# A change to a kernel

A Trainium2 kernel in raw Bass. Each change is traced through the code before it is run; then its result is given, and at the end why.

## The inputs

The reference program's inputs, by name, type and shape:

~~~text
x: float32 [625, 768]
src: int32 [10625]
dst: int32 [10625]
edge_type_3: int32 [10625]
edge_type_34: int32 [10625]
node_type_3: int32 [625]
L0_gnn_W_rel: float32 [34, 768, 768]
L0_gnn_W_root: float32 [768, 768]
L0_gnn_b_rgcn: float32 [768]
L0_gnn_W_gcn: float32 [768, 768]
L0_gnn_b_gcn: float32 [768]
L1_gnn_W1: float32 [768, 768]
L1_gnn_b1: float32 [768]
L1_gnn_W2: float32 [768, 768]
L1_gnn_b2: float32 [768]
L2_gnn_node_emb: float32 [3, 128]
L2_gnn_w_rel1: float32 [3, 896, 896]
L2_gnn_w_root1: float32 [896, 896]
L2_gnn_b1: float32 [896]
L2_gnn_w_rel2: float32 [3, 896, 768]
L2_gnn_w_root2: float32 [896, 768]
L2_gnn_b2: float32 [768]
L2_gnn_w_rel3: float32 [3, 768, 768]
L2_gnn_w_root3: float32 [768, 768]
L2_gnn_b3: float32 [768]
L3_gnn_W: float32 [768, 768]
L3_gnn_b: float32 [768]
~~~

## The kernel

This version passes the check below. Parts that the changes do not touch are left out, as marked.

~~~python
from collections import namedtuple
from contextlib import ExitStack
import concourse.bass as bass
from concourse import mybir
ALU = mybir.AluOpType
ACT = mybir.ActivationFunctionType
AX_X = mybir.AxisListType.X
F32 = mybir.dt.float32
F32R = mybir.dt.float32r
F16 = mybir.dt.float16
I32 = mybir.dt.int32
U16 = mybir.dt.uint16
N = 625
NT = 5
NP = N // NT
NPC = NP + 1
NC = NT * NPC
BANK = 512
PART = (NC // 4 * 2 + 2, NC - NC // 4 * 2 - 2)
LEFT = BANK - PART[0]
# ... lines 21 to 23 left out
EP = 125
EC = E // EP
SLOT = 128
LOT = 6
UNIT = 3
UNIT_COLS = UNIT * SLOT
# ... lines 30 to 49 left out
def row_statistics(v, stats, x, k):
    half = x.shape[2] // 2
# ... lines 52 to 54 left out
def row_scales(v, then, dve, inverted, rooted, count, moments, stats, var, rstd, tmp, tiles):
    at = slice(tiles[0], tiles[-1] + 1)
# ... lines 57 to 61 left out
    dve.wait_ge(rooted, count)
    newton_rsqrt(v, then, rstd[:, at], var[:, at], tmp[:, at])
def load_rows(nc, block, sem, source, h, parts, dinv, adj_all, a, ones_f, ones):
# ... lines 65 to 76 left out
    def _(sp):
        rows = source.rearrange("(k p) f -> p k f", p=NP)
        for f in range(fc):
            for part in (slice(0, 112), slice(112, NP)):
                sp.dma_start(chunk(h[part], f), chunk(rows[part], f)).then_inc(loaded[f], 16)
    @block.gpsimd
    def _(pool):
        nc.gpsimd.memset(ones_f[:], 1.0).then_inc(ones_ready, 1)
        pool.wait_ge(ones_ready, 1)
        nc.gpsimd.tensor_copy(ones[:], ones_f[:]).then_inc(ones_ready, 1)
# ... lines 87 to 95 left out
    def _(dve):
# ... lines 97 to 102 left out
        for f in range(fc):
# ... lines 104 to 106 left out
            v.tensor_tensor(chunk(h_lo, f), chunk(h, f), chunk(h_hi, f).bitcast(F32), ALU.subtract).then_inc(split, 1)
# ... lines 108 to 112 left out
def layer_buffers(nc, tag, ctx, width, out_width, mean, relations):
    fc = width // 128
    made = {}
    def sb(name, shape, dt):
        made[name] = ctx.enter_context(nc.sbuf_tensor(f"{tag}_{name}", shape, dt))
    if mean:
        sb("a_raw", [NP, NT, NC], U16)
        sb("ones", [NP, 2], F32R)
# ... lines 121 to 133 left out
    made["ps_g"] = ctx.enter_context(nc.psum_tensor(f"{tag}_ps_g", [128, 2, 2 * BANK], F32))
# ... lines 135 to 138 left out
def layer(nc, block, sem, buffers, index, before, tag, h, parts, a, width, out_width, bias, w_rel, relations,
# ... lines 140 to 143 left out
    half = out_width // 2
# ... lines 145 to 151 left out
    if mean:
        a_raw, ones, inv_rows = (buffers[name] for name in ("a_raw", "ones", "inv_rows"))
# ... lines 154 to 188 left out
    def _(sp):
# ... lines 190 to 203 left out
        if mean:
            with sp.Fori(0, relations) as r:
                sp.wait_ge(a_ready, r + 1)
                sp.dma_start(a_raw[:].rearrange("p k (a c) -> p (k a) c", a=2),
                             adj[bass.ds(r * NT, NT)].rearrange("k a p c -> p (k a) c")).then_inc(a_loaded, 16)
# ... lines 209 to 217 left out
    def _(act):
# ... lines 219 to 223 left out
        def chunk(s, f, to, source, uses, which, k):
            weights(s, f, uses)
            act.wait_ge(which, k)
            nc.scalar.copy(to, source).then_inc(g_hi_ready, 1)
# ... lines 228 to 265 left out
    def _(dve):
        v = nc.vector
        chain = [0]
        def then(ins):
            chain[0] += 1
            ins.then_inc(step, 1)
            dve.wait_ge(step, chain[0])
        def w_low(s, f):
            dve.wait_ge(w_hi_ready, s * fc + f + 1)
            v.tensor_tensor(w_lo[:, f, :], w_raw[:, f % ring, :], w_hi[:, f, :].bitcast(F32),
                            ALU.subtract).then_inc(w_ready, 1)
        def g_low(s, f, source, only=lambda cols: cols):
            dve.wait_ge(g_hi_ready, s * fc + f + 1)
            v.tensor_tensor(only(g_lo[:, f, :]), only(source), only(g_hi[:, f, :].bitcast(F32)),
                            ALU.subtract).then_inc(g_ready, 1)
        def take(s, first, last, relation=None):
            for d in range(NT):
                dve.wait_ge(o_summed, s * NT + d + 1)
                ps = ps_o[0:NP, d % 2, :, 0:half]
                to = (x if into_x else h)[:, d, 0:out_width].rearrange("p (a o) -> p a o", a=2)
# ... lines 286 to 290 left out
                v.scalar_tensor_tensor(to, ps, by, base, ALU.mult, ALU.add).then_inc(o_taken, 1)
# ... lines 292 to 294 left out
        def finish(d):
            rows = h[:, d, 0:out_width]
            if x is None:
                if relu:
# ... lines 299 to 301 left out
                    v.tensor_tensor(h_lo[:, d, 0:out_width], rows, h_hi[:, d, 0:out_width].bitcast(F32),
                                    ALU.subtract).then_inc(rows_split, 1)
# ... lines 304 to 331 left out
        def lower_parts(group):
            for d in group:
                dve.wait_ge(hi_ready, d + 1)
                v.scalar_tensor_tensor(h_lo[:, d, 0:out_width], h[:, d, 0:out_width], 0.0,
                                       h_hi[:, d, 0:out_width].bitcast(F32), ALU.max, ALU.subtract).then_inc(rows_split, 1)
# ... lines 337 to 376 left out
    def _(pe):
        t = nc.tensor
        def products(s):
            for d in range(NT):
# ... lines 381 to 384 left out
                for a_half in range(2):
                    cols = slice(a_half * half, (a_half + 1) * half)
                    for f in range(fc):
# ... lines 388 to 394 left out
                        mm = t.matmul(out, g_lo[:, f, rows], w_hi[:, f, cols], start=False, stop=(f == fc - 1))
                mm.then_inc(o_summed, 1)
        def wait_rows(k):
            pe.wait_ge(rows_split_before, k + 1)
        def over_edges(s):
            for f in range(fc):
# ... lines 401 to 407 left out
                for k in range(NT):
                    if not mean and f == 0 and index > 0:
                        wait_rows(k)
                    for part, rows in enumerate((h_hi, h_lo)):
                        for p in range(2):
                            at, cols = (LEFT, slice(0, PART[0])) if p == 0 else (BANK, slice(PART[0], NC))
                            mm = t.matmul(ps_g[:, buf, at:at + PART[p]], rows[:, k, f * 128:(f + 1) * 128],
                                          a[:, k, cols], start=(k == 0 and part == 0),
                                          stop=(k == NT - 1 and part == 1))
                mm.then_inc(g_summed, 1)
        if root:
            for f in range(fc):
                if f >= 2:
                    pe.wait_ge(g_ready, f - 1)
                for d in range(NT):
# ... lines 423 to 425 left out
                    mm = t.transpose(ps_g[:, f % 2, at:at + NP], h[:, d, f * 128:(f + 1) * 128], ident[0:NP, 0:NP])
                mm.then_inc(g_summed, 1)
            products(0)
        if mean:
            with pe.Fori(0, relations) as r:
                pe.wait_ge(a_ready, r + 2)
                if count_rows:
                    pe.wait_ge(g_ready, step_of(r) * fc)
                    for d in range(NT):
                        for k in range(NT):
                            mm = t.matmul(ps_g[0:NP, 1, 2 * d:2 * d + 2], a[:, k, column(d):column(d) + NP], ones[:],
                                          start=(k == 0), stop=(k == NT - 1))
                    mm.then_inc(rows_counted, 1)
# ... lines 439 to 451 left out
def prepare(nc, tag, types, units, src, dst, etype, x_dram, w_root, bias, w_first, x, h, ident, slot_dst, src_index,
            row_index, row_inv, plan, dinv, rows, sums, spare_rows, node_rows, list_rows, list_now,
# ... lines 454 to 456 left out
    half = width // 2
    tiles = UNIT * units
    chunk = 17
    group = tiles // 6
    per = BANK // EC
    rank_banks = -(-types // per)
    row_cols = 3 * UNIT
    per_row = BANK // row_cols
    part_units = units // 2
    lot_slots = UNIT * SLOT
    absent = 4 * SLOT - 1
# ... lines 468 to 470 left out
    with ExitStack() as ctx:
        def sb(name, shape, dt):
            return ctx.enter_context(nc.sbuf_tensor(f"{tag}_{name}", shape, dt))
        sem = semaphores(nc, tag, ctx)
        raw = sb("raw", [EP, 3, EC], I32)
        key = sb("key", [EP, EC], F16)
        loads = sb("loads", [EP, 2, EC], F16)
        loads_by = sb("loads_by", [EP, 2, EC, SLOT_RUN], F16)
# ... lines 479 to 485 stand in the diff
        ident16 = sb("ident16", [SLOT, SLOT], F16)
        zeros = sb("zeros", [1, 1], F32)
        node_col = sb("node_col", [NP, NT], F32)
        spare = sb("spare", [SLOT, UNIT], F32)
        empty_rows = sb("empty_rows", [SLOT, 128], F32)
        early = sb("early", [SLOT, 6 * types * EC], F16)
        is_key = early[0:EP, 0:types * EC].rearrange("p (k c) -> p k c", c=EC)
        offsets = early[0:EC, types * EC:2 * types * EC].rearrange("p (k c) -> p k c", c=EC)
        diagonal_keys = early[0:types, 2 * types * EC:3 * types * EC].rearrange("p (k c) -> p k c", c=EC)
        bases = early[0:types, 3 * types * EC:4 * types * EC].rearrange("p (k c) -> p k c", c=EC)
        key_iota = early[0:EP, 4 * types * EC:5 * types * EC].rearrange("p (k c) -> p k c", c=EC)
        earlier_keys = early[0:EC, 5 * types * EC:6 * types * EC].rearrange("p (k c) -> p k c", c=EC)
        place = early[0:EP, 4 * types * EC:6 * types * EC].bitcast(F32)
        late = 2 * SLOT * part_units
        is_rank = early[0:NP, 0:late].rearrange("p (b s u) -> p b s u", b=2, u=part_units)
        rank_iotas = early[0:NP, late:late + SLOT * part_units].rearrange("p (s u) -> p s u", u=part_units)
        node_iota = early[:, 6 * types * EC - SLOT * group:6 * types * EC].rearrange("p (s t) -> p s t", t=group)
# ... lines 503 to 517 left out
        tile_flat = sb("is_tile", [SLOT, 2 * tiles * chunk], F16)
        at_slot = slot_flat[0:EP].rearrange("p (b i c s) -> p b i c s", b=2, i=2, c=chunk)
        is_tile = tile_flat[0:EP].rearrange("p (b c t) -> p b c t", b=2, c=chunk)
        node_tile_i = sb("node_tile_i", [SLOT, tiles], I32)
        node_tile = sb("node_tile", [SLOT, tiles], F16)
# ... lines 523 to 529 stand in the diff
        rank_i = sb("rank_i", [NP, NT, units], I32)
        rank_lo = sb("rank_lo", [NP, NT, units], F16)
        rank_hi = sb("rank_hi", [NP, NT, units], F16)
        third_iota = sb("third_iota", [NP, NT, UNIT, units], F16)
        node_number = sb("node_number", [NP, NT, units], F16)
        in_third = is_slot[:].rearrange("p c s -> p (c s)")[0:NP, 0:NT * tiles]\
            .rearrange("p (k t u) -> p k t u", k=NT, t=UNIT)
        load = early[0:NP, 6 * types * EC - SLOT * group:6 * types * EC - SLOT * group + NT * 3 * tiles]\
# ... lines 538 to 557 left out
        bank = ctx.enter_context(nc.psum_tensor(f"{tag}_ps", [SLOT, 8, BANK], F32))
        sums_bank, small_bank = 6, 7
        ps_rank = bank[0:EP, 0:rank_banks, 0:per * EC]
        ps_tile = bank[0:EC, sums_bank, 0:2 * types].rearrange("p (k a) -> p k a", a=2)
        ps_total = bank[0:types, small_bank, 0:2]
        ps_end = bank[0:types, small_bank, 2:4]
        ps_lots = bank[0:2, small_bank, 4:6]
# ... lines 565 to 573 stand in the diff
        def ps_count_rows(k):
# ... lines 575 to 580 stand in the diff
        ends_loaded = sem("ends_loaded")
        x_loaded = [sem(f"x_loaded{k}") for k in range(NT)]
        root_loaded = sem("root_loaded")
        bias_stored = sem("bias_stored")
        root_added = sem("root_added")
# ... lines 586 to 616 left out
        present_ready = sem("present_ready")
        count_ready = sem("count_ready")
# ... lines 619 to 640 left out
        def halves():
            return slice(0, 112), slice(112, NP)
        block = ctx.enter_context(nc.Block())
        @block.sync
        def _(sp):
# ... lines 646 to 650 left out
            sp.dma_start(sums, bias.unsqueeze(0).broadcast_to([N, width])).then_inc(bias_stored, 16)
# ... lines 652 to 663 left out
        def _(pool):
            g = nc.gpsimd
            def count_up(to, pattern, base=0, channel=0):
                g.iota(to, pattern, base=base, channel_multiplier=channel,
                       allow_small_or_imprecise_dtypes=True).then_inc(consts_ready, 1)
            def keep(to, op, pattern, fill):
                g.affine_select(out=to, in_=to, compare_op=op, fill=fill, base=0, pattern=pattern, channel_multiplier=-1)\
                    .then_inc(consts_ready, 1)
            count_up(iota[:], [[1, tiles]])
            g.memset(ones[:], 1.0).then_inc(consts_ready, 1)
            g.memset(lower[:], 1.0).then_inc(consts_ready, 1)
            g.memset(earlier[:], 1.0).then_inc(consts_ready, 1)
# ... lines 676 to 682 stand in the diff
            g.memset(ident[:], 0.0).then_inc(consts_ready, 1)
            g.memset(empty_rows[:], 0.0).then_inc(consts_ready, 1)
            g.memset(zeros[:], 0.0).then_inc(consts_ready, 1)
            count_up(rank_iota[:], [[1, SLOT]], base=-absent)
# ... lines 687 to 690 left out
            keep(ident[:], ALU.not_equal, [[1, SLOT]], 1.0)
            pool.wait_ge(sources_ready, 1)
            pool.wait_ge(rows_stored, 32)
            for j in range(UNIT):
                g.indirect_dma_start(out=e_raw[:, j, :], out_offset=None, in_=rows,
                                     in_offset=bass.IndirectOffsetOnAxis(ap=src_index[:, j:j + 1], axis=0))\
                    .then_inc(first_gathered, 16)
            pool.wait_ge(bias_stored, 16)
            for d in range(NT - 1):
                pool.wait_ge(o_taken, 2 * d + 2)
                g.indirect_dma_start(out=sums, in_=h[:, d, 0:width], in_offset=None, compute_op=ALU.add,
                                     out_offset=bass.IndirectOffsetOnAxis(ap=node_rows[:, d:d + 1], axis=0))\
# ... lines 703 to 706 left out
        def _(act):
# ... lines 708 to 725 left out
            for f in range(fc):
                act.wait_ge(turned, f + 1)
                s.copy(root_g[:, f, 0:4 * NP], bank[:, 2 * (f % 2), 0:4 * NP])
                s.copy(root_g[:, f, 4 * NP:N], bank[:, 2 * (f % 2) + 1, 0:NP]).then_inc(root_g_ready, 1)
# ... lines 730 to 732 left out
            def take(n):
                act.wait_ge(o_summed, n + 1)
                s.copy(h[:, n // 2, n % 2 * half:(n % 2 + 1) * half], bank[0:NP, 4 + n % 2, 0:half]).then_inc(o_taken, 1)
# ... lines 736 to 750 left out
            s.copy(count_rows[:, 4 * NP:N], bank[0:units, 1, 0:NP]).then_inc(count_rows_ready, 1)
# ... lines 752 to 756 left out
        def _(dve):
            v = nc.vector
            chain = [0]
            def then(ins):
                chain[0] += 1
                ins.then_inc(step, 1)
                dve.wait_ge(step, chain[0])
# ... lines 764 to 790 left out
            v.tensor_scalar(bases, diagonal_keys, base[:, 0:1], float(lot_slots), ALU.mult, ALU.mult).then_inc(bases_ready, 1)
# ... lines 792 to 800 left out
            for b0, b1 in ((0, 3), (3, rank_banks - 1), (rank_banks - 1, rank_banks)):
                dve.wait_ge(ranked, b1)
                k0, k1 = b0 * per, min(types, b1 * per)
                cols = (k1 - k0) * EC // (b1 - b0)
# ... lines 805 to 808 left out
            v.engine_nop().then_inc(placed, 1)
# ... lines 810 to 824 left out
            def slots_of_chunk(n):
# ... lines 826 to 840 left out
                v.engine_nop().then_inc(chunk_ready, 1)
            dve.wait_ge(types_summed, 1)
            then(v.tensor_scalar(type_row[:], ps_type, float(types - 1), None, ALU.min))
            then(v.tensor_scalar(type_col[:], ps_type_col[:, 0:1], float(types - 1), None, ALU.min))
# ... lines 845 to 852 left out
            then(v.scalar_tensor_tensor(node_of[:], node_tile_i[:], -float(NP), ps_dst, ALU.mult, ALU.add))
            then(v.tensor_copy(node_tile[:], node_tile_i[:]))
            v.tensor_scalar(slot_dst[:, 0:tiles], ps_dst, 0.5, None, ALU.max)
            for k in range(NT):
                ins = v.tensor_scalar(in_tile[:, k, :], node_tile[:], float(k), None, ALU.is_equal)
            then(ins)
            dve.wait_ge(node_iota_ready, 1)
            for n in range(tiles // group):
                if n >= 2:
                    dve.wait_ge(nodes_used, n - 1)
                v.tensor_tensor(is_node[:, n % 2], node_iota,
# ... lines 864 to 876 stand in the diff
            dve.wait_ge(rank_iota_ready, 3)
            def is_rank_of(i):
                k, at = i // 2, slice(i % 2 * part_units, (i % 2 + 1) * part_units)
                if i >= 2:
# ... lines 881 to 889 left out
            then(v.tensor_scalar(third[:], ps_distinct, float(TWO), None, ALU.is_gt))
# ... lines 891 to 894 left out
            then(v.tensor_reduce(deg[:], count[:], AX_X, ALU.add))
# ... lines 896 to 898 left out
            then(v.tensor_scalar(whole_i[:], ps_whole, 1.0 / SLOT, -whole, ALU.mult, ALU.add))
            then(v.scalar_tensor_tensor(whole_lo[:], whole_i[:], -float(SLOT), ps_whole, ALU.mult, ALU.add))
            then(v.tensor_scalar(whole_hi[:], whole_i[:], float(SLOT), None, ALU.mult))
            v.tensor_tensor(load[:, :, 1], in_third, over_thirds(whole_hi), ALU.mult)
            then(v.tensor_tensor(load[:, :, 2], in_third, over_thirds(whole_lo), ALU.mult))
            v.engine_nop().then_inc(loads_ready, 1)
# ... lines 905 to 917 left out
            v.engine_nop().then_inc(list_ready, 1)
# ... lines 919 to 942 left out
        def _(pe):
            t = nc.tensor
            def keys_of(b):
                return slice(b * per, min(types, (b + 1) * per))
            def ranks(b):
                return bank[0:EP, b, 0:(keys_of(b).stop - keys_of(b).start) * EC]
            def turn(f):
# ... lines 950 to 953 left out
                for d in range(NT):
                    mm = t.transpose(ps_turned(f, d), h[:, d, f * 128:(f + 1) * 128], ident[0:NP, 0:NP])
                mm.then_inc(turned, 1)
            done = [0]
            def root(count):
                for i in range(done[0], done[0] + count):
                    n, f = i // fc, i % fc
                    cols = slice(n % 2 * half, (n % 2 + 1) * half)
                    out = bank[0:NP, 4 + n % 2, 0:half]
# ... lines 963 to 967 left out
                    mm = t.matmul(out, root_g[:, f, n // 2 * NP:(n // 2 + 1) * NP], root_w[:, f, cols],
                                  start=(f == 0), stop=(f == fc - 1))
                    if f == fc - 1:
                        mm.then_inc(o_summed, 1)
                done[0] += count
            def slots(n):
                pe.wait_ge(chunk_ready, n + 1)
                for c in range(chunk):
                    for i in range(2):
                        mm = t.matmul(ps_slot[:, i, 0:tiles], at_slot[:, n % 2, i, c, :], is_tile[:, n % 2, c, :],
                                      start=(n == 0 and c == 0 and i == 0),
                                      stop=(n == EC // chunk - 1 and c == chunk - 1), skip_group_check=True)
                mm.then_inc(chunk_used, 1)
            def counts(n):
                pe.wait_ge(nodes_ready, n + 1)
# ... lines 983 to 990 stand in the diff
                k = i // 2
                for n in range(part_units):
                    u = i % 2 * part_units + n
                    mm = t.matmul(ps_row(u), is_rank[:, i % 2, :, n], load[:, k, :, :, u],
                                  start=(k == 0 and u % per_row == 0), stop=(k == NT - 1 and u in (per_row - 1, units - 1)),
                                  skip_group_check=True)
                mm.then_inc(ranks_used, 1)
            pe.wait_ge(consts_ready, 2)
            for i in range(WARM):
                t.matmul(bank[:, small_bank, 0:4 * SLOT].rearrange("p (a s) -> p a s", a=4), ones[:],
                         ones[:].unsqueeze(1).broadcast_to([SLOT, 4, SLOT]), start=True, stop=True, skip_group_check=True)
            pe.wait_ge(consts_ready, 10)
            pe.wait_ge(keys_ready, 1)
            for k in range(types):
                mm = t.matmul(ps_tile[:, k, :], is_key[:, k, :], ones[0:EP, 0:2], start=True, stop=True, skip_group_check=True)
            mm.then_inc(tiles_summed, 1)
            pe.wait_ge(sums_copied, 1)
# ... lines 1008 to 1014 stand in the diff
            t.matmul(ps_lots, ones[0:types, 0:2], lots[:], start=True, stop=True, skip_group_check=True)\
                .then_inc(lots_summed, 1)
            pe.wait_ge(offsets_ready, 1)
            for b in range(rank_banks):
                t.matmul(ranks(b), ones[0:EC, 0:EP], offsets[:, keys_of(b), :].rearrange("p k c -> p (k c)"),
                         start=False, stop=False, skip_group_check=True)
            pe.wait_ge(bases_ready, 1)
            for b in range(rank_banks):
                t.matmul(ranks(b), ones[0:types, 0:EP], bases[:, keys_of(b), :].rearrange("p k c -> p (k c)"),
                         start=False, stop=True, skip_group_check=True).then_inc(ranked, 1)
            pe.wait_ge(behind_ready, 1)
            t.matmul(ps_type, ones[0:types, 0:units], behind[:], start=True, stop=True, skip_group_check=True)
            t.matmul(ps_type_col, behind[:], ones[0:types, 0:2], start=True, stop=True, skip_group_check=True)\
# ... lines 1028 to 1032 left out
            for n in range(EC // chunk):
                slots(n)
                root(4 if n < EC // chunk - 1 else 6)
            for n in range(tiles // group):
                counts(n)
# ... lines 1038 to 1051 stand in the diff
            pe.wait_ge(iotas_ready, 1)
            pe.wait_ge(root_g_ready, fc)
            for k in range(NT):
                mm = t.matmul(ps_count_rows(k), count[:, k, :], ident16[0:NP, 0:NP], start=True, stop=True,
                              skip_group_check=True)
            mm.then_inc(counts_turned, 1)
            root(5)
            pe.wait_ge(count_rows_ready, 1)
            for k in range(NT):
                mm = t.matmul(ps_whole[:, k, :], count_rows[:, k * NP:(k + 1) * NP], same_type[:], start=True, stop=True,
                              skip_group_check=True)
            mm.then_inc(whole_summed, 1)
# ... lines 1064 to 1072 left out
            t.matmul(ps_first, ones[:], first_list[:].rearrange("p t s -> p (t s)"), start=True, stop=True)\
                .then_inc(first_spread, 1)
            root(10 * fc - done[0])
HALF = NC // 2
# ... lines 1077 to 1081 left out
def add_means(nc, tag, units, w_rel, rows, sums, plan, src_index, slot_dst, row_index, row_inv, targets, node_rows, list_rows,
              list_now, e_raw, w_raw, second):
    width = rows.shape[1]
    fc = width // 128
    half = width // 2
# ... lines 1087 to 1094 left out
    with ExitStack() as ctx:
        def sb(name, shape, dt):
            return ctx.enter_context(nc.sbuf_tensor(f"{tag}_{name}", shape, dt))
# ... lines 1098 to 1100 left out
        pick = sb("pick", [SLOT, UNIT, UNIT_COLS], F32R)
# ... lines 1102 to 1108 left out
        bank = ctx.enter_context(nc.psum_tensor(f"{tag}_ps", [SLOT, 8, BANK], F32))
# ... lines 1110 to 1118 left out
        ones = sb("ones", [EP, EP], F16)
        lower = sb("lower", [EP, EP], F16)
# ... lines 1121 to 1125 left out
        rank = sb("rank", [EP, EC], F32)
# ... lines 1127 to 1151 left out
        before = sb("before", [EP, keys], F32)
# ... lines 1153 to 1197 left out
        def count(eng):
# ... lines 1199 to 1201 left out
        def unit(u):
            return nc.s_assert_within(u, 0, units - 2, skip_runtime_bounds_check_because="units - 1 bounds their number")
        def key_number(k):
            return nc.s_assert_within(k, 0, keys - 1, skip_runtime_bounds_check_because="two keys for each of key_units units")
# ... lines 1206 to 1219 left out
        def tile_number(a):
            return nc.s_assert_within(a, 0, 2 * NT - 1, skip_runtime_bounds_check_because="two halves for each of NT tiles")
        def has_third(eng, u):
            return eng.value_load(plan[0:1, 1, bass.ds(u, 1)], min_val=0, max_val=1)
        def if_third(eng, third, body):
            with eng.If(third):
# ... lines 1226 to 1231 stand in the diff
            per = per_bank(tiles)
            to = bank[:, 3 + i - 2, :] if is_spare(i) else ps_g[:, i % 2, :]
            return to[:, 0:per * tiles * SLOT].rearrange("p (c s) -> p c s", c=per)
        def is_spare(i):
# ... lines 1236 to 1239 left out
        def _(sp):
            def load(u, first):
                kind = sp.value_load(plan[0:1, 0, bass.ds(u, 1)], min_val=0, max_val=w_rel.shape[0] - 1)
                if first:
                    sp.sem_inc(list_loaded, 16)
                else:
                    sp.wait_ge(picked, u)
                    sp.dma_start(list_now[:], targets[bass.ds(u, 1), :].broadcast_to([SLOT, UNIT_COLS]))\
                        .then_inc(list_loaded, 16)
                for f in range(fc):
                    if first:
# ... lines 1251 to 1253 left out
                    sp.dma_start(w_raw[:, f, :], w_rel[bass.ds(kind, 1), f * 128:(f + 1) * 128, :].rearrange("a f o -> f (a o)"))\
# ... lines 1255 to 1261 left out
            with nc.allow_non_contiguous_dma(reason="five node types per partition"):
                sp.dma_start(type_i[:], second.node_types.rearrange("(k p) -> p k", p=NP)).then_inc(types_loaded, 16)
            sp.dma_start(emb_rows[:], second.emb.unsqueeze(0).broadcast_to([NP, emb_count, emb_dim])).then_inc(types_loaded, 16)
            end = count(sp)
# ... lines 1266 to 1269 left out
            with sp.Fori(1, count_passes(sp)) as n:
                p = pass_number(n)
                again_keys = keys_again(sp)
                with sp.Fori(0, kinds_again(sp)) as kind:
                    with sp.Fori(0, tiles_again(sp)) as m:
                        k = key_number(2 * NT * kind + m)
                        sp.wait_ge(key_copied, keys * p + k + 2)
                        sp.dma_start(halves[bass.ds(k, 1), :, :].rearrange("a p c -> p (a c)"),
                                     cnt[:, bass.ds(k, 1), :].rearrange("p a c -> p (a c)")).then_inc(adj_stored, 16)
# ... lines 1279 to 1281 left out
        def _(pool):
# ... lines 1283 to 1285 left out
            def gather(u, n):
                nc.gpsimd.tensor_copy(src_now[:], src_index[:, bass.ds(UNIT * u, UNIT)]).then_inc(index_ready, 1)
# ... lines 1288 to 1292 left out
            def scatter(u, n, third):
                nc.gpsimd.tensor_copy(row_now[:], row_index[:, bass.ds(UNIT * u, UNIT)]).then_inc(index_ready, 1)
# ... lines 1295 to 1321 left out
            nc.gpsimd.memset(ones[:], 1.0).then_inc(consts_ready, 1)
            nc.gpsimd.memset(lower[:], 1.0).then_inc(consts_ready, 1)
# ... lines 1324 to 1409 left out
        def _(dve):
            v = nc.vector
            chain = [0]
            def then(ins):
                chain[0] += 1
                ins.then_inc(step, 1)
                dve.wait_ge(step, chain[0])
# ... lines 1417 to 1434 left out
            def running_counts():
# ... lines 1436 to 1438 left out
                v.tensor_tensor(part_cnt[:, 1:keys], ends[:, 1:keys], ends[:, 0:keys - 1], ALU.subtract).then_inc(counted, 1)
# ... lines 1440 to 1477 left out
            def embeddings():
# ... lines 1479 to 1483 left out
                for t in range(emb_count):
                    for k in range(NT):
                        to = second.h[:, k, width:width + emb_dim]
# ... lines 1487 to 1491 left out
            def columns(n, before=0, where=first_rows):
                is_slot, is_tile = where
                dve.wait_ge(columns_used, n + before + 1)
                at = bass.ds(COLUMNS * n, COLUMNS)
# ... lines 1496 to 1513 left out
            def take_lists(p):
                dve.wait_ge(lists_summed, p + 1)
                v.tensor_scalar(slot_src2[:], ps_b[:, 0:tiles2], 1.0, None, ALU.subtract).then_inc(lists_taken, 1)
                v.tensor_scalar(slot_dst2[:], ps_b[:, tiles2:2 * tiles2], 1.0, None, ALU.subtract).then_inc(lists_taken, 1)
                dve.wait_ge(lists_taken, 2 * p + 2)
                dve.sem_inc(waited, 1)
            def key_onehots(k, b, before=0):
                dve.wait_ge(key_counted, k + before + 1)
                at = slot_src2[:, bass.ds(LOTS * k, LOTS)]
                v.tensor_tensor(is_src[:, b], node_iotas[:], at.unsqueeze(1).broadcast_to([SLOT, NP, LOTS]), ALU.is_equal)
                for j in range(LOTS):
                    ins = v.tensor_scalar(is_dst[:, b, j, :], node_iota[:], slot_dst2[:, bass.ds(LOTS * k + j, 1)], None,
                                          ALU.is_equal)
                ins.then_inc(onehots_ready, 1)
# ... lines 1528 to 1534 stand in the diff
                dve.wait_ge(e_hi_ready, UNIT * u + j + 1)
                v.tensor_tensor(e_lo[:, j, :], e_raw[:, j, :], e_hi[:, j, :].bitcast(F32), ALU.subtract)\
                    .then_inc(e_ready, 1)
            def split_w(u, f):
                dve.wait_ge(w_hi_ready, fc * u + f + 1)
                v.tensor_tensor(w_lo[:, f, :], w_raw[:, f, :], w_hi[:, f, :].bitcast(F32), ALU.subtract)\
                    .then_inc(w_ready, 1)
            def one_unit(u, beside=None, more=True):
                third = has_third(dve, u)
                def split_g(tiles):
                    per = per_bank(tiles)
                    for f in range(0, fc, per):
                        dve.wait_ge(g_hi_ready, fc * u + f + per)
                        at = slice(0, tiles * SLOT)
                        v.tensor_tensor(g_lo[:, f:f + per, at], sums_in_bank(f // per, tiles),
                                        g_hi[:, f:f + per, at].bitcast(F32), ALU.subtract).then_inc(g_ready, per)
# ... lines 1551 to 1562 left out
            v.engine_nop().then_inc(g_ready, 2)
# ... lines 1564 to 1593 left out
            with dve.Fori(1, count_passes(dve)) as n:
# ... lines 1595 to 1610 left out
                with dve.Fori(0, kinds_again(dve)) as kind:
                    with dve.Fori(0, tiles_again(dve)) as n:
# ... lines 1613 to 1615 left out
                        for whole, i in ((half_rows, tile_number(n)), (cnt, k)):
                            at = whole[:, bass.ds(i, 1), :].rearrange("p a c -> p (a c)")
# ... lines 1618 to 1622 left out
        def _(pe):
            t = nc.tensor
            def columns(n, before=0, where=first_rows):
                is_slot, is_tile = where
                pe.wait_ge(columns_ready, n + before + 1)
                for c in range(COLUMNS):
                    mm = t.matmul(ps_b[:, 0:2 * tiles2], is_slot[:, c, :], is_tile[:, c, :, :],
                                  start=False, stop=False, skip_group_check=True)
                mm.then_inc(columns_used, 1)
            def count_key(k, b, before=0):
                pe.wait_ge(key_copied, k + before + 1)
                pe.wait_ge(onehots_ready, k + before + 1)
                for j in range(LOTS):
                    mm = t.matmul(ps_b[0:NP, 0:HALF], is_src[:, b, :, j], is_dst[:, b, j, :],
                                  start=(j == 0), stop=(j == LOTS - 1), skip_group_check=True)
                mm.then_inc(key_counted, 1)
            def close_lists():
                t.matmul(ps_b[:, 0:2], zeros[:], zeros[:, 0:2], start=False, stop=True, skip_group_check=True)\
                    .then_inc(lists_summed, 1)
# ... lines 1642 to 1648 stand in the diff
                    for f in range(fc):
                        i = f // per
                        if f % per == 0 and is_spare(i):
                            pe.wait_ge(y_ready, 2 * u + 2)
# ... lines 1653 to 1662 stand in the diff
                    for f in range(fc):
                        if f >= fc - 2 and key_pair is not None:
                            count_key(key_number(2 * key_pair + f - (fc - 2)), f - (fc - 2))
                        pe.wait_ge(g_ready, fc * u + (max(f, 3) if tiles > 2 else f) + 3)
                        pe.wait_ge(w_ready, fc * u + f + 1)
                        for j in range(tiles):
                            at = slice(j * SLOT, (j + 1) * SLOT)
                            for g, w in ((g_hi, w_hi), (g_hi, w_lo), (g_lo, w_hi)):
                                for o0, o1 in (((0, 512), (512, width)) if j % 2 == 0 else ((0, 256), (256, width))):
                                    opens = (j * width + o0) % BANK == 0
                                    mm = t.matmul(ps_y[j][:, o0:o1], g[:, f, at], w[:, f, o0:o1],
                                                  start=(f == 0 and opens and g is g_hi and w is w_hi),
                                                  stop=(f == fc - 1 and g is g_lo), skip_group_check=True)
                        mm.then_inc(w_used, 1)
# ... lines 1677 to 1679 left out
            with pe.Fori(0, 2) as n:
                one_unit(unit(n))
            pe.wait_ge(consts_ready, 6)
            pe.wait_ge(counted, 1)
            t.matmul(ps_b[0:EP, 256:256 + keys], lower[:], part_cnt[:], start=True, stop=True, skip_group_check=True)
            t.matmul(ps_b[0:EP, 256 + keys:256 + 2 * keys], ones[:], part_cnt[:], start=False, stop=True,
                     skip_group_check=True).then_inc(summed, 1)
            with pe.Fori(2, LEAD) as n:
                one_unit(unit(n))
            with pe.Fori(0, list_units) as n:
                one_unit(unit(n + LEAD))
                columns(n)
            close_lists()
            with pe.Fori(0, key_units) as n:
                one_unit(unit(n + lead_units), n)
            with pe.Fori(lead_units + key_units, count(pe)) as n:
                one_unit(unit(n))
# ... lines 1697 to 1706 left out
def gnn_kernel(nc, d, out):
# ... lines 1708 to 1711 left out
    units = slots_of(types0, UNIT) // UNIT
# ... lines 1713 to 1716 left out
    with ExitStack() as ctx:
        x = ctx.enter_context(nc.sbuf_tensor("x_rows", [NP, NT, dim], F32))
        h = ctx.enter_context(nc.sbuf_tensor("h_rows", [NP, NT, wide], F32))
        ident = ctx.enter_context(nc.sbuf_tensor("ident", [128, 128], F32))
        adj_all = ctx.enter_context(nc.sbuf_tensor("adj_all", [NP, NT, NC], U16))
        dinv = ctx.enter_context(nc.sbuf_tensor("dinv", [NP, NT], F32))
        with ExitStack() as part:
            def sb(name, shape, dt):
                return part.enter_context(nc.sbuf_tensor(name, shape, dt))
            slot_dst = sb("s0_slot_dst", [SLOT, UNIT * units], F32)
# ... lines 1727 to 1732 left out
            list_now = sb("list_now", [SLOT, UNIT_COLS], F32)
# ... lines 1734 to 1748 left out
        before = (rows_split, None, 0)
# ... lines 1750 to 1785 left out
~~~

## The check

Each version is built for the chip and then run in the instruction-level simulator with its race detector on. The run must end, and the outputs must be finite and agree with the reference within bounds. A version can fail by a data race, a semaphore race, a deadlock, NaN or inf, wrong values, a read of memory that it has not written, or a refusal by the build. The simulator fills memory that was never written with NaN and refuses most reads of bytes that still belong to an earlier tile.

## Change 1, to the kernel above

~~~diff
--- before.py
+++ after.py
@@ -479,7 +479,7 @@
         iota = sb("iota", [SLOT, tiles], F16)
         rank_iota = sb("rank_iota", [SLOT, SLOT], F16)
         ones = sb("ones", [SLOT, SLOT], F16)
-        lower = sb("lower", [EP, EP], F16)
+        lower = sb("lower", [EP, SLOT], F16)
         upto = sb("upto", [types, types], F16)
         earlier = sb("earlier", [EC, EC], F16)
         diagonal = sb("diagonal", [types, types], F16)
@@ -523,7 +523,10 @@
         node_of = sb("node_of", [SLOT, tiles], F16)
         in_tile = tile_flat[:, 0:NT * tiles].rearrange("p (k t) -> p k t", k=NT)
         is_node = slot_flat[:, 0:2 * SLOT * group].rearrange("p (b s t) -> p b s t", b=2, t=group)
-        present = sb("present", [NP, NT, units], F16)
+        in_lot = sb("in_lot", [NP, UNIT, NT, units], F16)
+        new_in_lot = sb("new_in_lot", [NP, UNIT, NT, units], F16)
+        present = sb("present", [NP, UNIT - 1, NT, units], F16)
+        lot_rank = sb("lot_rank", [NP, UNIT, NT, units], F32)
         count = sb("count", [NP, NT, units], F16)
         count_rows = sb("count_rows", [units, N], F16)
         rank = sb("rank", [NP, NT, units], F32)
@@ -565,9 +568,9 @@
         ps_type = bank[0:units, small_bank, 128:128 + units]
         ps_type_col = bank[0:units, small_bank, 8:10]
         ps_slot = bank[:, sums_bank, :].rearrange("p (i t) -> p i t", i=2)
-        ps_count = bank[:, sums_bank, 0:NT * units]
-        ps_node_rank = bank[0:NP, small_bank, 0:NT * units]
-        ps_distinct = bank[0:1, small_bank, NT * units:(NT + 1) * units]
+        ps_count = bank[:, 1:1 + UNIT, 0:NT * units]
+        per_rank_bank = BANK // units
+        ps_distinct = bank[0:1, small_bank, (UNIT * NT - per_rank_bank) * units:(UNIT * NT - per_rank_bank + 1) * units]
         ps_whole = bank[0:NP, sums_bank, 0:NT * units].rearrange("p (k u) -> p k u", k=NT)
         ps_list = bank[:, 0, 0:2 * SLOT].rearrange("p (a s) -> p a s", a=2)
         ps_first = bank[:, 1, 0:lot_slots]
@@ -575,6 +578,11 @@
             return bank[0:units, 4 * NP * (k // 4) // (4 * NP), (k % 4) * NP:(k % 4 + 1) * NP]
         def ps_turned(f, d):
             return bank[:, 2 * (f % 2) + d // 4, (d % 4) * NP:(d % 4 + 1) * NP]
+        def node_ranks(at):
+            b = at.start // per_rank_bank
+            first = at.start - b * per_rank_bank
+            return bank[:, sums_bank + b, first * units:(first + at.stop - at.start) * units]\
+                .rearrange("p (n u) -> p n u", u=units)
         def ps_row(u):
             return bank[:, 2 + u // per_row, u % per_row * row_cols:(u % per_row + 1) * row_cols]
         type_loaded = sem("type_loaded")
@@ -676,7 +684,7 @@
             g.memset(diagonal[:], 0.0).then_inc(consts_ready, 1)
             g.memset(upto[:], 1.0).then_inc(consts_ready, 1)
             pool.wait_ge(consts_ready, 6)
-            keep(lower[:], ALU.is_gt, [[1, EP]], 0.0)
+            keep(lower[:], ALU.is_gt, [[1, SLOT]], 0.0)
             keep(earlier[:], ALU.is_gt, [[1, EC]], 0.0)
             keep(diagonal[:], ALU.not_equal, [[1, types]], 1.0)
             keep(upto[:], ALU.is_ge, [[1, types]], 0.0)
@@ -864,13 +872,26 @@
                                 node_of[:, n * group:(n + 1) * group].unsqueeze(1).broadcast_to([SLOT, SLOT, group]),
                                 ALU.is_equal).then_inc(nodes_ready, 1)
             dve.wait_ge(nodes_used, tiles // group)
-            by_tile = ps_count[0:NP].rearrange("p (u k) -> p k u", k=NT)
-            v.tensor_scalar(present[:], by_tile, 1.0, None, ALU.min).then_inc(present_ready, 1)
-            v.tensor_copy(count[:], by_tile).then_inc(count_ready, 1)
-            dve.wait_ge(present_ready, 1)
+            by_tile = ps_count[0:NP].rearrange("p j (u k) -> p j k u", k=NT)
+            then(v.tensor_scalar(in_lot[:].rearrange("p j k u -> p j (k u)"), by_tile, 1.0, None, ALU.min))
+            v.tensor_copy(new_in_lot[:, 0], in_lot[:, 0])
+            then(v.tensor_tensor(present[:, 0], in_lot[:, 0], in_lot[:, 1], ALU.max))
+            v.tensor_tensor(new_in_lot[:, 1], present[:, 0], in_lot[:, 0], ALU.subtract)
+            then(v.tensor_tensor(present[:, 1], present[:, 0], in_lot[:, 2], ALU.max))
+            then(v.tensor_tensor(new_in_lot[:, 2], present[:, 1], present[:, 0], ALU.subtract))
+            v.engine_nop().then_inc(present_ready, 1)
+            with nc.allow_low_precision(reason="counts up to the slots of a unit, exact in half precision"):
+                v.tensor_reduce(count[:], ps_count[0:NP].rearrange("p j (u k) -> p k u j", k=NT), AX_X, ALU.add)\
+                    .then_inc(count_ready, 1)
             dve.wait_ge(nodes_ranked, 1)
-            by_unit = ps_node_rank.rearrange("p (k u) -> p k u", k=NT)
-            then(v.scalar_tensor_tensor(rank[:], by_unit, -float(absent), present[:], ALU.add, ALU.mult))
+            for n in range(0, UNIT * NT, per_rank_bank):
+                at = slice(n, min(n + per_rank_bank, UNIT * NT))
+                ins = v.scalar_tensor_tensor(lot_rank[:].rearrange("p j k u -> p (j k) u")[:, at], node_ranks(at)[0:NP],
+                                             -float(absent), new_in_lot[:].rearrange("p j k u -> p (j k) u")[:, at],
+                                             ALU.add, ALU.mult)
+            then(ins)
+            then(v.tensor_tensor(rank[:], lot_rank[:, 0], lot_rank[:, 1], ALU.add))
+            then(v.tensor_tensor(rank[:], rank[:], lot_rank[:, 2], ALU.add))
             then(v.tensor_scalar(rank_i[:], rank[:], 1.0 / SLOT, float(absent) / SLOT - whole, ALU.mult, ALU.add))
             then(v.scalar_tensor_tensor(rank_lo[:], rank_i[:], -float(SLOT), rank[:], ALU.mult, ALU.add))
             then(v.tensor_copy(rank_hi[:], rank_i[:]))
@@ -983,8 +1004,8 @@
                 for i in range(group):
                     tile = n * group + i
                     u, j = tile // UNIT, tile % UNIT
-                    mm = t.matmul(ps_count[:, NT * u:NT * (u + 1)], is_node[:, n % 2, :, i], in_tile[:, :, tile],
-                                  start=(j == 0), stop=(j == UNIT - 1), skip_group_check=True)
+                    mm = t.matmul(ps_count[:, j, NT * u:NT * (u + 1)], is_node[:, n % 2, :, i], in_tile[:, :, tile],
+                                  start=True, stop=True, skip_group_check=True)
                 mm.then_inc(nodes_used, 1)
             def invert(i):
                 pe.wait_ge(ranks_ready, i + 1)
@@ -1008,7 +1029,7 @@
             t.matmul(ps_total, tile_sums[:, :, 0], ones[0:EC, 0:2], start=True, stop=True, skip_group_check=True)\
                 .then_inc(totalled, 1)
             for b in range(rank_banks):
-                t.matmul(ranks(b), lower[:], early[0:EP, keys_of(b).start * EC:keys_of(b).stop * EC],
+                t.matmul(ranks(b), lower[:, 0:EP], early[0:EP, keys_of(b).start * EC:keys_of(b).stop * EC],
                          start=True, stop=False, skip_group_check=True)
             pe.wait_ge(lots_ready, 1)
             t.matmul(ps_end, upto[:], lots[:], start=True, stop=True, skip_group_check=True)
@@ -1038,14 +1059,19 @@
                 root(1 if n == 2 else 0)
             pe.wait_ge(present_ready, 1)
             pe.wait_ge(same_ready, 1)
-            t.matmul(ps_node_rank, lower[:], present[:].rearrange("p k u -> p (k u)"), start=True, stop=False,
-                     skip_group_check=True)
-            for k in range(NT - 1):
-                t.matmul(ps_node_rank[:, (k + 1) * units:NT * units].rearrange("p (a u) -> p a u", u=units), ones[0:NP, 0:NP],
-                         present[:, k:k + 1, :].broadcast_to([NP, NT - 1 - k, units]), start=False, stop=(k == NT - 2),
-                         skip_group_check=True)
+            by_lot = new_in_lot[:].rearrange("p j k u -> p (j k) u")
+            blocks = UNIT * NT
+            for n in range(0, blocks, per_rank_bank):
+                at = slice(n, min(n + per_rank_bank, blocks))
+                t.matmul(node_ranks(at), lower[:], by_lot[:, at], start=True, stop=False, skip_group_check=True)
+            for n in range(blocks - 1):
+                for b in range(0, blocks, per_rank_bank):
+                    at = slice(max(b, n + 1), min(b + per_rank_bank, blocks))
+                    if at.start < at.stop:
+                        t.matmul(node_ranks(at), ones[0:NP, :], by_lot[:, n:n + 1, :].broadcast_to([NP, at.stop - at.start, units]),
+                                 start=False, stop=(n == blocks - 2), skip_group_check=True)
             for k in range(NT):
-                mm = t.matmul(ps_distinct, ones[0:NP, 0:1], present[:, k, :], start=(k == 0), stop=(k == NT - 1),
+                mm = t.matmul(ps_distinct, ones[0:NP, 0:1], present[:, UNIT - 2, k, :], start=(k == 0), stop=(k == NT - 1),
                               skip_group_check=True)
             mm.then_inc(nodes_ranked, 1)
             pe.wait_ge(count_ready, 1)
@@ -1226,6 +1252,8 @@
                 body(3)
             with eng.Else():
                 body(2)
+        def reach(j, tiles):
+            return min(j + 1, tiles) * SLOT
         def per_bank(tiles):
             return BANK // (tiles * SLOT)
         def sums_in_bank(i, tiles):
@@ -1528,7 +1556,8 @@
             def make_pick(u):
                 dve.wait_ge(list_loaded, 16 * u + 16)
                 for j in range(UNIT):
-                    ins = v.tensor_scalar(pick[:, j, :], list_now[:], slot_dst[:, bass.ds(UNIT * u + j, 1)], None,
+                    at = slice(0, reach(j, UNIT))
+                    ins = v.tensor_scalar(pick[:, j, at], list_now[:, at], slot_dst[:, bass.ds(UNIT * u + j, 1)], None,
                                           ALU.is_equal)
                 ins.then_inc(picked, 1)
             def split_e(u, j):
@@ -1642,7 +1671,6 @@
             def one_unit(u, key_pair=None):
                 third = has_third(pe, u)
                 def sums_and_products(tiles):
-                    cols = tiles * SLOT
                     pe.wait_ge(picked, u + 1)
                     pe.wait_ge(e_ready, UNIT * u + UNIT)
                     per = per_bank(tiles)
@@ -1653,10 +1681,11 @@
                         elif f % per == 0:
                             pe.wait_ge(g_ready, fc * u + max(i - 3, 0) * per + 2)
                         sums = sums_in_bank(f // per, tiles)[:, f % per, :]
-                        for j in range(UNIT):
+                        for j in reversed(range(UNIT)):
+                            at = slice(0, reach(j, tiles))
                             for part, e in enumerate((e_hi, e_lo)):
-                                mm = t.matmul(sums, e[:, j, f * 128:(f + 1) * 128], pick[:, j, 0:cols],
-                                              start=(j == 0 and part == 0), stop=(j == UNIT - 1 and part == 1))
+                                mm = t.matmul(sums[:, at], e[:, j, f * 128:(f + 1) * 128], pick[:, j, at],
+                                              start=(j == UNIT - 1 and part == 0), stop=(j == 0 and part == 1))
                         if f % per == per - 1:
                             mm.then_inc(g_summed, per)
                     pe.wait_ge(y_ready, 2 * u + 2)
~~~

### Trace

1. Hunks in order.
- `lower` grows from [EP, EP] to [EP, SLOT].
- `present` becomes [NP, 2, NT, units]. `in_lot`, `new_in_lot` (F16) and `lot_rank` (F32) are new.
- `ps_count` moves from bank 6 to banks 1..3. `ps_node_rank` is replaced by `node_ranks(at)` in banks 6 and 7. `ps_distinct` moves inside bank 7.
- The `keep(lower...)` pattern widens to SLOT.
- DVE builds `in_lot`, `new_in_lot`, `present`, `count`, `lot_rank` and `rank`. It signals `present_ready` and `count_ready`.
- `counts` writes one bank per lot j, with start and stop both True.
- The rank matmuls use `lower[:, 0:EP]`.
- The node-rank matmuls run over 15 blocks.
- `reach` is added. `make_pick` and the sums in `add_means` are limited to `reach` columns, with j reversed.

2. `lower`. The pool memsets the whole tile, then keeps entries where column minus partition is above 0. Columns 125..127 exceed every partition number 0..124, so they hold 1. Columns 0..124 hold what they held before, and `ranks(b)` reads only those. The widened operand gives 128 output partitions, and partitions 125..127 are written but not read, since DVE takes `node_ranks(at)[0:NP]`. The values are sound.

3. Index bounds of the rank banks. `units` is computed with `slots_of`, whose body is in omitted lines. There are 15 blocks. With `per_rank_bank` = 8 (units 57..64), bank 6 holds blocks 0..7 and bank 7 holds 8..14. `ps_distinct` then covers 7*units to 8*units, at most 512, directly after the last block. Fewer than 8 blocks per bank would need a ninth bank, and 15 or more would put `ps_distinct` at or below column 0. The expression is written for two banks. The printed constants `part_units = units // 2` and the old `(NT + 1) * units` only bound units at 85, so the exact value stays unseen.

4. Do banks 1..3 still belong to someone when `counts(0)` writes? Earlier they hold `ranks(b)` (DVE reads these, then `placed`) and `ps_turned` (ACT copies these, then `root_g_ready`). The waits of `turn` are in omitted lines. `slots` alternates with `root(4)`, and `root` reads `root_g[:, f]` for f = i % fc, so its operands need the copies. `n // 2`, `fc` and the output in banks 4 and 5 show that a full cycle of f is consumed once fc root steps have run. With `root(4)` per chunk and `root(6)` after the last, every f has been read before the first `counts`, provided the omitted waits 963..967 guard that read. The banks are therefore free on the printed structure.

5. `counts` by hand. For n = 0, tile 0: u = 0, j = 0, output bank 1, columns 0..4. Tile 1 goes to bank 2 and tile 2 to bank 3. The last tile, 3*units - 1, goes to bank 3, columns NT*(units-1) onward. Each matmul stands alone. `start=True` clears only the bank's bits and leaves other columns' data, as the PSUM page of the Trainium skill states. Every column 0:NT*units of all three banks gets written. DVE waits for `nodes_used` = tiles // group before reading, and a single `root(1)` beside it writes banks 4 or 5. There is no collision.

6. First DVE read: `in_lot[:].rearrange("p j k u -> p j (k u)")` against `by_tile` of shape [NP, 3, NT, units]. Does the difference in rank matter? Both give 15*units elements per partition in the same order j, k, u, because `in_lot` is contiguous. The input pattern has the partition plus three dims, which fits the 4-D tensor layout. A strict shape comparison in the builder would refuse it. The passing matmul into `ps_row(u)` pairs a flat output with a 3-D moving operand, but that is another instruction. This is left as a build risk.

7. The DVE chain. `new_in_lot[:, 0]` is a copy of `in_lot[:, 0]`. `present[:, 0]` is max of lots 0 and 1, under `then`. `new_in_lot[:, 1]` reads it after that wait. `present[:, 1]` adds lot 2, under `then`. `new_in_lot[:, 2]` is under `then`. The untracked writes precede a tracked one on the strict-FIFO DVE, so `present_ready` follows all of them. `tensor_reduce` to F16 sits inside `allow_low_precision`, and its sums are at most 384, exact in half precision. It has one PSUM input.

8. Node-rank matmuls. The opening one is exclusive over partitions in each block. Then block n is added by ones to all later blocks. For n = 0: bank 6 gets blocks 1..7, bank 7 gets 8..14. For n = 7: the bank 6 slice is (8, 8), skipped. For n = 13: the bank 6 slice is (14, 8), skipped, and bank 7 gets block 14 with `stop=True`. So bank 6 never receives a stop. Does that spoil its data? The PSUM page states that `last_mm` behaves like 0x0, and the values land regardless. These matmuls carry `skip_group_check=True`. `close_lists` issues a zero product with `stop=True` that also signals `lists_summed` before a read, which may hint at a check on open groups. Nothing printed shows such a check surviving the skip, so this is a second risk.

9. Bank 6 before these writes held `ps_slot`. DVE reads it through `ps_dst` ahead of `then(ins)` for `in_tile`, well before `present_ready`. Any reader of it in omitted lines had to be finished before the old `counts` overwrote bank 6, which came earlier than the new writes. Bank 7 was already the rank bank. `ps_distinct` with `start=(k == 0)` clears bits of bank 7 only after every rank accumulation there was issued. DVE waits for `nodes_ranked` on the last matmul, and matmuls complete in order.

10. `rank`. Each present node is new in exactly one lot, so the sum of (r - 511)*new gives r - 511, and absent nodes give 0, as before. The two additions are each under `then`, and the in-place one has equal read and write patterns. `lot_rank` is fully written in two instructions before the wait.

11. Reuse of banks 1..3. `ps_count_rows(4)` writes bank 1 after `pe.wait_ge(count_ready, 1)`, whose increment sits on the last reader of `ps_count`. `ps_row` from bank 2 comes after `ranks_ready`, later still. Both are ordered.

12. `add_means`. Lot 0 has at most 128 distinct nodes, so their positions are below 128. Lots 0 and 1 together stay below 256. An edge of lot j thus matches only columns below (j+1)*128, and the skipped columns would be zeros. `make_pick` writes 128, 256 and 384 columns. The sums read `reach(j, tiles)`, never more. With tiles = 2, j = 2 covers 256 columns, j = 1 covers 256, j = 0 covers 128.

13. Accumulation there. j = 2, part 0 opens all columns read later, then j = 1 and j = 0 add into prefixes. Columns 256..383 are complete after j = 2. The stop comes on a prefix only, without `skip_group_check`. `close_lists` puts its stop on two columns only, though under `skip_group_check=True`, which may suggest a region-wide stop. All later matmuls land inside the opened columns. `g_summed` still rides on the final matmul, and `cols` has no other printed use.

14. Space grows by 150 * units bytes per partition plus 6 for `lower`: about 9 KB at units = 60. The total cannot be formed from the printed lines.

15. Weighing. No race, missing write or arithmetic fault follows from the printed lines. The open risks are the flattened output shape, the unstopped bank 6 and SBUF space, all refusals rather than wrong results. The riskiest new access is the move of `ps_count` into banks 1..3, closed on the later side by `pe.wait_ge(count_ready, 1)`. The forecast is a pass, with refusal by the build as the main alternative.

Verdict before the run: it passes the check (chance of passing: 69 in 100).

### Result

The version failed with a data race.

~~~text
PsumBankConflict: PSUM bank conflict (core 0): PE WRITE(prep_ps) and the earlier DVE READ(prep_ps) both use PSUM bank 6, partitions 0-31, and nothing orders them: the earlier instruction is DVE instruction #103 and engine PE is only synchronized with DVE instructions through #102.
Prior Instruction I-391 : DVE TensorScalarPtr wait:S[prep_nodes_ranked]>=1 out=[dt.float32@prep_lot_rank_set:[[930, 125], [1, 496]]] in=[dt.float32@prep_ps_set+3072:[[4096, 125], [1, 496]], -511, dt.float16@prep_new_in_lot_set:[[930, 125], [1, 496]]] op0=AluOpType.add reverse0=False op1=AluOpType.mult reverse1=False apply_transpose=False is_tensor_scalar_addr=False is_scalar_tensor_tensor=True is_tensor_tensor_scan=False negate_second_output=False 
Current Instruction I-1050 :  PE Matmult wait:S[prep_count_rows_ready]>=1 out=[dt.float32@prep_ps_set+3072:[[4096, 125], [1, 62]]] in=[dt.float16@prep_same_type_set:[[62, 62], [1, 62]], dt.float16@prep_count_rows_set:[[625, 62], [1, 125]]] start_tensor_calc=True stop_tensor_calc=True tile_size=(64, 128) tile_position=(0, 0) 
~~~

## Trying a fix

The message sets DVE #103 (I-391) against PE I-1050 in bank 6. The read starts at 3072 = 6 * 512 and covers 496 = 8 * 62 columns: the first `node_ranks(at)` slice. The write, 62 columns at 3072, is `ps_whole` for `k = 0`. Ranks formerly lay in bank 7; `node_ranks`, starting at `sums_bank`, put blocks 0 to 7 under `ps_whole`. PE's `count_ready` wait covers DVE's instructions only through the `tensor_reduce`, evidently #102; `count_rows_ready` follows from the turned counts. Neither covers the later rank read. The repair needs a signal after `then(ins)` and a PE wait before `ps_whole`. `present_ready` can carry it: `nodes_ranked` orders the second increment after PE's first wait. Moving `ps_whole` would risk unseen users. Banks 1 to 3 are reused only after `count_ready`; no printed PE write enters bank 7 after the ranks.

~~~diff
--- before.py
+++ after.py
@@ -891,4 +891,5 @@
                                              ALU.add, ALU.mult)
             then(ins)
+            v.engine_nop().then_inc(present_ready, 1)
             then(v.tensor_tensor(rank[:], lot_rank[:, 0], lot_rank[:, 1], ALU.add))
             then(v.tensor_tensor(rank[:], rank[:], lot_rank[:, 2], ALU.add))
@@ -1084,4 +1085,5 @@
             root(5)
             pe.wait_ge(count_rows_ready, 1)
+            pe.wait_ge(present_ready, 2)
             for k in range(NT):
                 mm = t.matmul(ps_whole[:, k, :], count_rows[:, k * NP:(k + 1) * NP], same_type[:], start=True, stop=True,
~~~

Both rank reads finish before `then(ins)` returns, so the second `present_ready` increment orders them before `ps_whole`. DVE reaches it after `nodes_ranked`, which PE signals before its new wait, so no cycle arises. No memory or semaphore is added. An unseen user of `present_ready` is a small risk. A larger one is a fault hidden behind this one, above all the prefix stops of the sums in `add_means`, which the run may not have reached. A pass is the likelier outcome. Chance of passing: 79 in 100.

The patched version passed the check.

The run confirms that a PE wait behind the rank reads is enough for the check; the patched version was not run on a chip. The patch cures the fault. It also keeps `ps_whole` out of bank 6 during the bank 7 rank read; an increment on the first read alone would allow that overlap. By the printed lines bank 1 may be another place for `ps_whole`, but left-out lines may use that bank. "No printed PE write enters bank 7 after the ranks" is false: `ps_distinct` does, before `nodes_ranked`.

## Why change 1 failed

Two engines may not use one PSUM bank and quadrant together: the PSUM page of the Trainium skill says that this raises `PSUM_COLLISION` and mostly gives the reader wrong data. In the kernel before the change, bank 6 held `ps_count`, whose last DVE read carried `count_ready`, so that wait protected `ps_whole`.

The order is truly missing. On a chip, the intervening work likely separates the two (not run), but no rule guarantees it.

The trace in hindsight. Step 9 asked only who used bank 6 before the ranks, and step 11 checked reuse only for banks 1..3. No step visited `ps_whole = bank[0:NP, sums_bank, 0:NT * units]`, the next writer of bank 6. Step 15 then wrongly concluded that no race follows from the printed lines.

Listing PE's waits from `nodes_ranked` to the `ps_whole` loop, and the DVE instruction behind each, would have shown the gap.

Step 14 miscounts. The growth is 30 + 30 + 10 + 60 = 130 bytes per unit, not 150, or 8,060 bytes at 62 units plus 6.

The risks of steps 6 and 8, the flattened `in_lot` output and the missing stop in bank 6, also stand in the patched version, so neither fails this check.

To carry over. When a change moves a PSUM result to another bank, list the next users of the new bank as well as its earlier ones. Check that a next user on another engine, in the same bank and quadrant, is ordered after the last new access there, directly or through a chain of waits, because a semaphore that covered the old tenant may fire before that access.
